# A change to a kernel

A Trainium2 kernel in raw Bass. Each change is traced through the code before it is run; then its result is given, and at the end why.

## The inputs

From the reference program:

~~~python
kernel_name = 'mk_adaln_ffn_d1_seqx_r8_3a8685'
~~~

The reference program's inputs, by name, type and shape:

~~~text
x: float32 [32, 32, 512]
itok_B_0_23: int32 [32]
L0_cond_W: float32 [512, 512]
L0_cond_b: float32 [512]
L0_cond_lora_As: float32 [32, 512, 16]
L0_cond_lora_Bs: float32 [32, 16, 512]
L0_ffn_router_w: float32 [512, 16]
L0_ffn_router_b: float32 [16]
L0_ffn_router_bias: float32 [16]
L0_ffn_ew1: float32 [16, 512, 128]
L0_ffn_eb1: float32 [16, 128]
L0_ffn_ew2: float32 [16, 512, 128]
L0_ffn_eb2: float32 [16, 128]
L0_ffn_ew3: float32 [16, 128, 512]
L0_ffn_eb3: float32 [16, 512]
L0_ffn_sw1: float32 [512, 256]
L0_ffn_sb1: float32 [256]
L0_ffn_sw2: float32 [512, 256]
L0_ffn_sb2: float32 [256]
L0_ffn_sw3: float32 [256, 512]
L0_ffn_sb3: float32 [512]
~~~

## The kernel

This version passes the check below. Parts that the changes do not touch are left out, as marked.

~~~python
from contextlib import ExitStack
import concourse.bass as bass
from concourse import mybir
F32 = mybir.dt.float32
F32R = mybir.dt.float32r
I32 = mybir.dt.int32
U32 = mybir.dt.uint32
BF16 = mybir.dt.bfloat16
ALU = mybir.AluOpType
ACT = mybir.ActivationFunctionType
AX = mybir.AxisListType
P = 128
SEQS, SEQ_LEN, DIM = 32, 32, 512
T = SEQS * SEQ_LEN
TILES = T // P
KC = DIM // P
SLOTS, RANK = 32, 16
LORA_SCALE = 32 / RANK
SEQ_PER_GROUP = P // RANK
COLS, QUARTER = 32, P // 32
GROUPS_L = SEQS * RANK // P
GT = T // GROUPS_L
E, INTER, SHARED = 16, 128, 256
GROUPS, PER_GROUP, LIM, K = 4, 4, 2, 2
PAIRS = 4
TOP = 8
BLOCKS = (K * T + E * (P - 1)) // P
FULL = K * T // P
BPAD = 32
W12 = KC * 2 * INTER
IC = SHARED // P
HALF = T // 2
XCHUNKS = GROUPS_L + 1
WARM_UP = 16
LOW_ON_PE = (5, 6, 7)
STACK = 96
BIG = 3.0e38
UNROLL = 4
AHEAD = UNROLL + 2
XT_RING = 4
EXPERTS_PER_LOAD = 4
ARENA_KIB = 180
LOOP_END = BLOCKS - BLOCKS % UNROLL
DRAINED = BLOCKS - LOOP_END
Y_RING = UNROLL
LOOP_AT, LEFT_AT, LOW_AT = range(BPAD, BPAD + 3)
STORED_AT, LOW_STORED_AT = BPAD + 4, BPAD + 4 + Y_RING
LOW_BLOCKS = (K * T - T) // P
# ... lines 49 to 52 left out
def program(nc, x, xT, seq_slot, condWT, cond_b, lora, router_w, router_b, router_bias,
            w12, b12, w3, b3s, sw12, sb12, sw3, out):
    xt_rows = nc.dram_tensor("xt_rows", (T, DIM), F32, kind="Internal").ap()
    y_rows = nc.dram_tensor("y_rows", (K * T + BLOCKS * P, DIM), F32, kind="Internal").ap()
    with ExitStack() as ctx:
        def sb(name, shape, dt=F32):
            return ctx.enter_context(nc.sbuf_tensor(name, shape, dt))
        def sem(name):
            return ctx.enter_context(nc.semaphore(name))
        bank = [ctx.enter_context(nc.psum_tensor(f"bank{i}", [P, 512], F32)) for i in range(8)]
        rw_raw = sb("rw_raw", [P, KC, E])
        rw_split = sb("rw_split", [P, KC, 2, E], F32R)
# ... lines 65 to 77 left out
        def at(kib, name, shape, dt=F32):
            return nc.alloc_sbuf_tensor_at(name, shape, dt, offset=arena_at + kib * 1024)
# ... lines 80 to 90 left out
        w3_sb = at(64, "w3_sb", [P, E * DIM])
        xtT_split = [(at(96, "xtT_h0", [P, KC, HALF], F32R), at(104, "xtT_l0", [P, KC, HALF], F32R)),
                     (at(112, "xtT_h1", [P, KC, HALF], F32R), at(120, "xtT_l1", [P, KC, HALF], F32R))]
        b12_sb = at(96, "b12_sb", [P, E * 2 * INTER])
        x_sb = at(112, "x_sb", [P, TILES, DIM])
        sw12_split = at(128, "sw12_h", [P, 2, KC, SHARED], F32R), at(136, "sw12_l", [P, 2, KC, SHARED], F32R)
        xgT_sb = at(128, "xgT_sb", [P, 2, KC, P])
        y_ring = at(132, "y_ring01", [P, 2, DIM]), at(176, "y_ring23", [P, 2, DIM])
        pre_sb = at(136, "pre_sb", [P, 2, 2 * INTER])
        gl_sb = at(138, "gl_sb", [P, 2, INTER])
        h_sb = at(139, "h_sb", [P, 2, INTER])
        hT_sb = at(140, "hT_sb", [P, 2, P])
        sw3_raw = at(144, "sw3_raw", [P, IC, DIM])
        sw3_split = at(148, "sw3_h", [P, IC, DIM], F32R), at(144, "sw3_l", [P, IC, DIM], F32R)
        xt_ring = at(148, "xt_ring01", [P, 2, DIM]), at(176, "xt_ring23", [P, 2, DIM])
        lora_raw = at(152, "lora_raw", [P, 2, 2 * DIM])
        loraA_sb = at(160, "loraA_sb", [P, 2, KC, P])
        loraB_split = at(168, "loraB_h", [P, 2, DIM], F32R), at(172, "loraB_l", [P, 2, DIM], F32R)
        onehot_off = at(152, "onehot_off", [P, K * TILES, P], F32R)
        hsT_sb = at(160, "hsT_sb", [P, IC, T])
        hsT_split = at(152, "hsT_h", [P, IC, T], F32R), at(160, "hsT_l", [P, IC, T], F32R)
        blk_tok = at(168, "blk_tok", [P, K * TILES, BPAD], F32R)
        blk_hit = at(172, "blk_hit", [P, K * TILES, BPAD])
        selpos = at(170, "selpos", [P, K, TILES, E])
        xg_sb = at(168, "xg_sb", [P, 4, DIM])
        sg_sb = at(176, "sg_sb", [P, 2, HALF])
        ident = sb("ident", [P, P])
        ones = sb("ones", [P, P])
        upper_b = sb("upper_b", [P, P], BF16)
        ones_b = sb("ones_b", [P, P], BF16)
        lmask = sb("lmask", [P, SEQ_PER_GROUP, SEQ_LEN])
        tri16 = sb("tri16", [P, E, E])
        cols_i = sb("cols_i", [P, P], I32)
        cols = sb("cols", [P, BPAD])
        part_i = sb("part_i", [P, 1], I32)
        part16_i = sb("part16_i", [P, 1], I32)
        part16 = sb("part16", [P, 1])
        slot_no_i = sb("slot_no_i", [P, BPAD], I32)
        both = sb("both", [2 * E, E])
        slot_i = sb("slot_i", [P, GROUPS_L], I32)
        slot_f = sb("slot_f", [P, GROUPS_L])
        slot_f2 = sb("slot_f2", [P, GROUPS_L])
        lora_row = sb("lora_row", [P, GROUPS_L], I32)
        lgT = sb("lgT", [2 * E, 2 * P])
        rb_col = sb("rb_col", [2 * E, 1])
        lgs = sb("lgs", [P, TILES, E])
        ex = sb("ex", [P, TILES, E])
        sc = sb("sc", [P, TILES, E])
        sc1 = sb("sc1", [P, TILES, E])
        best = sb("best", [P, TILES, TOP])
        best_at = sb("best_at", [P, TILES, TOP], U32)
        pick = sb("pick", [P, TILES, K], U32)
        val = sb("val", [P, K, TILES])
        tmp = sb("tmp", [P, TILES, E])
        red = sb("red", [P, TILES])
        red2 = sb("red2", [P, TILES])
# ... lines 147 to 152 left out
        base = sb("base", [P, E])
# ... lines 154 to 178 left out
        slot_no = sb("slot_no", [P, BPAD])
        seq_in, small_in, x_in, b12_in, sw3_in = (
            sem("seq_in"), sem("small_in"), sem("x_in"), sem("b12_in"), sem("sw3_in"))
        condW_in = [sem(f"condW_in{k}") for k in range(KC)]
        xT_in = [sem(f"xT_in{c}") for c in range(XCHUNKS)]
        sw12_in, experts_in = sem("sw12_in"), sem("experts_in")
        lora_in = [sem(f"lora_in{g}") for g in range(GROUPS_L)]
        condW_hi, condW_done, rw_hi, rw_done = sem("condW_hi"), sem("condW_done"), sem("rw_hi"), sem("rw_done")
        xT_hi, xT_done, sw12_hi, sw12_done = sem("xT_hi"), sem("xT_done"), sem("sw12_hi"), sem("sw12_done")
        loraA_copied, loraB_hi, loraB_done = (
            sem("loraA_copied"), sem("loraB_hi"), sem("loraB_done"))
        lhT_hi, lhT_done, xtT_hi, xtT_done = sem("lhT_hi"), sem("lhT_done"), sem("xtT_hi"), sem("xtT_done")
        pool_step, consts_ready = sem("pool_step"), sem("consts_ready")
        lora_row_ready = sem("lora_row_ready")
        loraA_turned, lh_done, lh_masked = sem("loraA_turned"), sem("lh_done"), sem("lh_masked")
        cond_done, xt_ready, xt_turned = sem("cond_done"), sem("xt_ready"), sem("xt_turned")
        xt_stored = [sem(f"xt_stored{s}") for s in range(XT_RING)]
        lgT_done, lgT_copied = sem("lgT_done"), sem("lgT_copied")
        logits_done, shifted, exp_done, dve_step = sem("logits_done"), sem("shifted"), sem("exp_done"), sem("dve_step")
        chosen_ready, counts_done, ranks_done, onehots_ready, slots_done = (
            sem("chosen_ready"), sem("counts_done"), sem("ranks_done"), sem("onehots_ready"), sem("slots_done"))
        hs_hi, hs_done, sw3_hi, sw3_done = sem("hs_hi"), sem("hs_done"), sem("sw3_hi"), sem("sw3_done")
        b3s_in, b3s_hi, b3s_done, gate_ones = sem("b3s_in"), sem("b3s_hi"), sem("b3s_done"), sem("gate_ones")
        ahead_read, low_known, low_stored = sem("ahead_read"), sem("low_known"), sem("low_stored")
# ... lines 203 to 218 left out
        def xT_place(g):
            return xT_raw2 if g == 2 else xT_raw[:, g % 3]
        def xt_place(i):
            return xt_ring[i % XT_RING // 2][:, i % 2, :]
        def y_place(s):
            return y_ring[s % Y_RING // 2][:, s % 2, :]
        def stored(eng, at, least):
            return [eng.value_load(eid[0:1, at + s:at + s + 1], min_val=16 * least // Y_RING,
                                   max_val=16 * -(-BLOCKS // Y_RING)) for s in range(Y_RING)]
        def cond_bank(i):
            return bank[(0, 1, 7)[i % 3]]
        def hidden_bank(u, m):
            return bank[((7, 0), (2, 3), (1, 5), (7, 6))[u][m]]
        def shared_bank(i):
            return bank[(7, 0, 1, 2, 3, 4, 5, 6)[i]]
        def low_tiles(first, i, n=1):
            return low_sb[:, bass.ds(first + i * DIM, n * DIM)]
        def low_at(eng):
            return eng.value_load(eid[0:1, LOW_AT:LOW_AT + 1], min_val=0, max_val=UPPER_W12)
        def last_group(eng):
            return eng.value_load(eid[0:1, LOOP_AT:LOOP_AT + 1], min_val=FULL - UNROLL, max_val=LOOP_END - UNROLL)
        def blocks_left(eng):
            return eng.value_load(eid[0:1, LEFT_AT:LEFT_AT + 1], min_val=0, max_val=DRAINED)
        def each_group(eng, first, top, group):
            with eng.Fori(first, FULL, UNROLL) as b:
                group(b)
            with eng.If(top >= FULL):
                with eng.Fori(FULL, LOOP_END, UNROLL) as b:
                    with eng.If(b < top + UNROLL):
                        group(b)
        def drained(eng, left, drain):
            for n in range(1, DRAINED + 1):
                with eng.If(left == n):
                    drain(n)
        def load_experts(eng, first, last, w_sb, w):
            n, width = min(EXPERTS_PER_LOAD, last - first), w.shape[-1]
            for e in range(first, last, n):
                eng.dma_start(w_sb[:, e * width:(e + n) * width].rearrange("p (e c) -> p e c", e=n),
                              w[e:e + n].rearrange("e p c -> p e c")).then_inc(experts_in, 16)
        def xT_chunk(c):
            return (0, slice(c, c + 1)) if c < 2 else (c - 1, slice(0, 2))
        block = ctx.enter_context(nc.Block())
        @block.sync
        def _(sp):
            sp.dma_start(slot_i[:], seq_slot).then_inc(seq_in, 16)
            def load_xT(c):
                g, tiles = xT_chunk(c)
                if c == 4:
                    sp.wait_ge(xT_done, 2)
                    sp.wait_ge(lh_done, 1)
                sp.dma_start(xT_place(g)[:, tiles],
                             xT.rearrange("(g i) p k t -> g p i k t", i=2)[g][:, tiles]).then_inc(xT_in[c], 16)
# ... lines 271 to 274 left out
            sp.dma_start(condb_sb[:], cond_b.partition_broadcast(P)).then_inc(small_in, 16)
            sp.dma_start(rw_raw[:], router_w).then_inc(small_in, 16)
            sp.dma_start(rb_col[:], router_b).then_inc(small_in, 16)
            sp.dma_start(rbias_sb[:], router_bias.partition_broadcast(P)).then_inc(small_in, 16)
            sp.dma_start(sb12_sb[:], sb12).then_inc(small_in, 16)
            sp.dma_start(b3s_raw[:], b3s).then_inc(b3s_in, 16)
            load_xT(3)
            sp.wait_ge(condW_done, KC)
            sp.dma_start(sw12_raw[:], sw12).then_inc(sw12_in, 16)
            sp.dma_start(sw3_raw[:], sw3).then_inc(sw3_in, 16)
            load_xT(4)
            for i in range(TILES):
                sp.wait_ge(xt_ready, i + 1)
                sp.dma_start(xt_rows[i * P:(i + 1) * P, :], xt_place(i)).then_inc(xt_stored[i % XT_RING], 16)
                if i % 2 == 1:
                    sp.wait_ge(cond_done, i + 1)
                    load_experts(sp, E // 2 + i - 1, E // 2 + i + 1, w12_sb, w12)
            sp.wait_ge(sw12_done, 2)
            sp.wait_ge(xT_done, XCHUNKS)
            load_experts(sp, 0, E, w3_sb, w3)
            sp.wait_ge(sh_up_done, IC)
            sp.dma_start(b12_sb[:], b12.partition_broadcast(P)).then_inc(b12_in, 16)
            sp.wait_ge(sh_up_done, 2 * IC)
            for i in range(TILES):
                sp.wait_ge(y_copied, UNROLL + i)
                sp.dma_start(x_sb[:, i, :], x[i * P:(i + 1) * P, :]).then_inc(x_in, 16)
            by_tile = y_rows[0:K * T, :].rearrange("(k i p) d -> k p i d", k=K, p=P)
            sp.wait_ge(low_known, 1)
            first = low_at(sp)
            low_counts = stored(sp, LOW_STORED_AT, LOW_BLOCKS)
            counts = stored(sp, STORED_AT, FULL)
# ... lines 306 to 322 left out
        @block.gpsimd
        def _(pool):
            pool.iota(part_i[:], pattern=[[0, 1]], base=0, channel_multiplier=1).then_inc(consts_ready, 1)
            pool.iota(cols_i[:], pattern=[[1, P]], base=0, channel_multiplier=0).then_inc(consts_ready, 1)
            pool.iota(slot_no_i[:], pattern=[[P, BPAD]], base=0, channel_multiplier=1).then_inc(consts_ready, 1)
            pool.memset(ident[:], 0.0).then_inc(pool_step, 1)
            pool.memset(lmask[:], LORA_SCALE).then_inc(pool_step, 1)
            pool.memset(ones[:], 1.0).then_inc(pool_step, 1)
            pool.memset(tri16[:], 1.0).then_inc(pool_step, 1)
            pool.memset(both[:], 0.0).then_inc(pool_step, 1)
            pool.wait_ge(pool_step, 5)
            pool.affine_select(out=ident[:], in_=ident[:], compare_op=ALU.not_equal, fill=1.0, base=0,
                               pattern=[[-1, P]], channel_multiplier=1).then_inc(consts_ready, 1)
            pool.affine_select(out=lmask[:], in_=lmask[:], compare_op=ALU.is_ge, fill=0.0, base=0,
                               pattern=[[-RANK, SEQ_PER_GROUP], [0, SEQ_LEN]],
                               channel_multiplier=1).then_inc(pool_step, 1)
            pool.wait_ge(pool_step, 6)
            pool.affine_select(out=lmask[:], in_=lmask[:], compare_op=ALU.is_ge, fill=0.0, base=RANK - 1,
                               pattern=[[RANK, SEQ_PER_GROUP], [0, SEQ_LEN]],
                               channel_multiplier=-1).then_inc(pool_step, 1)
            pool.wait_ge(pool_step, 7)
            pool.tensor_tensor(lmask[:, 0:QUARTER], lmask[:, 0:QUARTER], lmask[:, QUARTER:], ALU.add).then_inc(consts_ready, 1)
            def gather_lora(g):
                if g >= 2:
                    pool.wait_ge(loraA_turned, g - 1)
                    pool.wait_ge(loraB_done, g - 1)
                pool.indirect_dma_start(lora_raw[:, g % 2, :], None, lora,
                                        bass.IndirectOffsetOnAxis(ap=lora_row[:, g:g + 1], axis=0)).then_inc(lora_in[g], 16)
            pool.wait_ge(lora_row_ready, 1)
            gather_lora(0)
            gather_lora(1)
            for e in (0, E):
                pool.affine_select(out=both[:], in_=both[:], compare_op=ALU.not_equal, fill=1.0, base=-e,
                                   pattern=[[-1, E]], channel_multiplier=1).then_inc(pool_step, 1)
                pool.wait_ge(pool_step, 8 + e // E)
            pool.affine_select(out=upper_b[:], in_=ones[:], compare_op=ALU.is_gt, fill=0.0, base=0,
                               pattern=[[1, P]], channel_multiplier=-1).then_inc(consts_ready, 1)
            pool.tensor_copy(ones_b[:], ones[:]).then_inc(consts_ready, 1)
            pool.affine_select(out=tri16[:], in_=tri16[:], compare_op=ALU.is_gt, fill=0.0, base=0,
                               pattern=[[1, E], [-1, E]], channel_multiplier=0).then_inc(consts_ready, 1)
            gather_lora(2)
            gather_lora(3)
            pool.wait_ge(logits_done, PAIRS)
            pool.memset(gate[:], 0.0).then_inc(pool_step, 1)
            pool.wait_ge(pool_step, 10)
            pool.memset(gate[:, :, E:E + 1], 1.0).then_inc(gate_ones, 1)
            pool.memset(gate[:, :, 32 + E:32 + E + 1], 1.0).then_inc(gate_ones, 1)
            by_block = [P, K * TILES, BPAD]
            pool.wait_ge(blk_hit_ready, 1)
            pool.tensor_tensor(blk_tok[:], blk_hit[:], pair_row[:].unsqueeze(2).to_broadcast(by_block), ALU.mult
                               ).then_inc(blk_tok_ready, 1)
            pool.wait_ge(slot_tok_ready, 1)
            for s in range(XT_RING):
                pool.wait_ge(xt_stored[s], 16 * TILES // XT_RING)
            def gather(b):
                if b >= 4:
                    pool.wait_ge(xg_turned, b - 3)
                pool.indirect_dma_start(xg_sb[:, b % 4, :], None, xt_rows,
                                        bass.IndirectOffsetOnAxis(ap=slot_tok[:, b:b + 1], axis=0)
                                        ).then_inc(gathered[b % 4], 16)
            def scatter(b):
                pool.wait_ge(y_copied, b + 1)
                pool.indirect_dma_start(y_rows, bass.IndirectOffsetOnAxis(ap=slot_row[:, b:b + 1], axis=0),
                                        y_place(b), None).then_inc(y_scattered[b % Y_RING], 16)
            def group(g):
                for b in range(g * UNROLL, (g + 1) * UNROLL):
                    if b + AHEAD < BPAD:
                        gather(b + AHEAD)
                    scatter(b)
# ... lines 392 to 409 left out
        def _(act):
            def hi_xT(c):
                g, tiles = xT_chunk(c)
                act.wait_ge(xT_in[c], 16)
                act.copy(xT_split[g][0][:, tiles], xT_place(g)[:, tiles]).then_inc(xT_hi, 1)
            def hi_condW(k):
                act.wait_ge(condW_in[k], 16)
                act.copy(condW_split[0][:, k, :], condW_raw[:, k, :]).then_inc(condW_hi, 1)
            def hi_lora(g):
                act.wait_ge(loraA_turned, g + 1)
                if g >= 2:
                    act.wait_ge(lh_done, g - 1)
                act.copy(loraA_sb[:, g % 2], bank[5][:].rearrange("p (k r) -> p k r", k=KC)).then_inc(loraA_copied, 1)
                if g >= 2:
                    act.wait_ge(cond_done, 2 * g - 2)
                act.copy(loraB_split[0][:, g % 2], lora_raw[:, g % 2, DIM:2 * DIM]).then_inc(loraB_hi, 1)
            def hi_lhT(g):
                act.wait_ge(lh_masked, g + 1)
                if g >= 1:
                    act.wait_ge(cond_done, 2 * g)
                act.copy(lhT_split[0][:, 0:P], lhT_sb[:, 0:P]).then_inc(lhT_hi, 1)
            def hi_xtT(i):
                act.wait_ge(xt_turned, i + 1)
                n, t = i * P // HALF, i * P % HALF
                act.copy(xtT_split[n][0][:, :, t:t + P],
                         bank[2 + i % 2][:].rearrange("p (k t) -> p k t", k=KC)).then_inc(xtT_hi, 1)
            def exps(q):
                tiles = slice(2 * q, 2 * q + 2)
                act.wait_ge(shifted, q + 1)
                act.activation(ex[:, tiles], lgs[:, tiles], ACT.Exp).then_inc(exp_done, 1)
            def copy_lgT(q):
                act.wait_ge(lgT_done, q + 1)
                act.activation(lgT[:], bank[6][0:2 * E, 0:2 * P], ACT.Identity, bias=rb_col[:, 0:1]).then_inc(lgT_copied, 1)
            for k in (0, 1, 3):
                act.dma_start(condW_raw[:, k, :], condWT[k]).then_inc(condW_in[k], 16)
            hi_condW(0)
            hi_xT(0)
            for k in range(1, KC):
                hi_condW(k)
            hi_xT(1)
            hi_xT(2)
            hi_lora(0)
            hi_lhT(0)
            for i in range(TILES):
# ... lines 454 to 467 left out
                if i in (3, 4):
                    if i == 3:
                        act.wait_ge(sw12_in, 16)
                    act.copy(sw12_split[0][:, i - 3], sw12_raw[:, i - 3]).then_inc(sw12_hi, 1)
            copy_lgT(PAIRS - 1)
            exps(PAIRS - 1)
            for s in range(2, XT_RING):
                act.wait_ge(xt_stored[s], 16 * TILES // XT_RING)
            def gate_silu(u):
                act.wait_ge(sh_gate_done, u + 1)
                if u >= 2:
                    act.wait_ge(sh_hidden, u - 1)
                act.activation(sg_sb[:, u % 2, :], hidden_bank(u, 0)[:], ACT.Silu,
                               bias=sb12_sb[:, 0, u % IC:u % IC + 1]).then_inc(sh_silu, 1)
            def hi_hs(u):
                act.wait_ge(sh_hidden, u + 1)
                n, c = u // IC, u % IC
                act.copy(hsT_split[0][:, c, n * HALF:(n + 1) * HALF], hsT_sb[:, c, n * HALF:(n + 1) * HALF]).then_inc(hs_hi, 1)
            for u in range(3):
                gate_silu(u)
            act.wait_ge(slots_done, 1)
            hi_hs(0)
            hi_hs(1)
            for s in range(2):
                act.wait_ge(xt_stored[s], 16 * TILES // XT_RING)
            act.wait_ge(sw3_in, 16)
            act.copy(sw3_split[0][:], sw3_raw[:]).then_inc(sw3_hi, 1)
            hi_hs(2)
            act.wait_ge(b3s_in, 16)
            act.copy(b3s_split[:], b3s_raw[:]).then_inc(b3s_hi, 1)
            gate_silu(3)
            def copy_xgT(b, s):
                act.wait_ge(xg_turned, b + 1)
                act.copy(xgT_sb[:, s % 2], bank[s % 2][:].rearrange("p (k t) -> p k t", k=KC)).then_inc(xgT_copied, 1)
            def silu(b, s):
                act.wait_ge(pre_ready, b + 1)
                act.activation(gl_sb[:, s % 2, :], pre_sb[:, s % 2, 0:INTER], ACT.Silu).then_inc(act_ready, 1)
            def copy_hT(b, s):
                act.wait_ge(h_turned, b + 1)
                act.copy(hT_sb[:, s % 2, :], bank[4][:, 0:P]).then_inc(hT_copied, 1)
            def steps(b, s):
                copy_hT(b, s)
                copy_xgT(b + 2, s + 2)
                silu(b + 1, s + 1)
            act.wait_ge(sh_up_done, 2 * IC)
            copy_xgT(0, 0)
            copy_xgT(1, 1)
            for n in range(2):
                act.wait_ge(gateT_done, n + 1)
                act.copy(gateT[:, n * 512:(n + 1) * 512], bank[4 + n][0:STACK, :]).then_inc(gateT_copied, 1)
            silu(0, 0)
            hi_hs(3)
            act.wait_ge(eid_ready, 1)
            top = last_group(act)
            left = blocks_left(act)
            def group(b):
                for s in range(UNROLL):
                    steps(b + s, s)
            def drain(n):
                for s in range(n):
                    copy_hT(top + (UNROLL + s), s)
                    if s + 2 < n:
                        copy_xgT(top + (UNROLL + s + 2), s + 2)
                    if s + 1 < n:
                        silu(top + (UNROLL + s + 1), s + 1)
# ... lines 533 to 537 left out
        def _(dve):
            made = [0]
            def then(ins):
                made[0] += 1
                ins.then_inc(dve_step, 1)
                dve.wait_ge(dve_step, made[0])
            def over_tiles(ap, n=TILES):
                return ap.unsqueeze(1).to_broadcast([P, n, E])
            def over_experts(ap, n=TILES):
                return ap.unsqueeze(2).to_broadcast([P, n, E])
# ... lines 548 to 552 left out
            then(dve.tensor_scalar(slot_f2[:], slot_f[:], float(RANK), None, ALU.mult))
            dve.tensor_scalar(lora_row[:], slot_f2[:], part16[:, 0:1], None, ALU.add).then_inc(lora_row_ready, 1)
            then(dve.tensor_copy(cols[:], cols_i[:, 0:BPAD]))
            then(dve.tensor_copy(slot_no[:], slot_no_i[:]))
            then(dve.tensor_scalar(pair_row[:], slot_no[:, 0:K * TILES], float(-K * T), None, ALU.add))
            def rest(lo, whole, hi, made_sem):
                dve.tensor_tensor(lo, whole, hi.bitcast(F32), ALU.subtract).then_inc(made_sem, 1)
            def lo_condW(k):
                dve.wait_ge(condW_hi, k + 1)
                rest(condW_split[1][:, k, :], condW_raw[:, k, :], condW_split[0][:, k, :], condW_done)
            def lo_xT(c):
                g, tiles = xT_chunk(c)
                hi, lo = xT_split[g]
                dve.wait_ge(xT_hi, c + 1)
                rest(lo[:, tiles], xT_place(g)[:, tiles], hi[:, tiles], xT_done)
            def lo_lora(g):
                dve.wait_ge(loraB_hi, g + 1)
                rest(loraB_split[1][:, g % 2], lora_raw[:, g % 2, DIM:2 * DIM], loraB_split[0][:, g % 2], loraB_done)
            def mask_lh(g):
                dve.wait_ge(lh_done, g + 1)
                halves = "p (h t) -> p h t"
                dve.tensor_tensor(lhT_sb[:, 0:P].rearrange(halves, h=2),
                                  bank[4][:, 0:P // 2].unsqueeze(1).to_broadcast([P, 2, P // 2]),
                                  lmask[:, 0:QUARTER].rearrange("p q r -> p (q r)").rearrange(halves, h=2), ALU.mult
                                  ).then_inc(lh_masked, 1)
                dve.wait_ge(lhT_hi, g + 1)
                rest(lhT_split[1][:, 0:P], lhT_sb[:, 0:P], lhT_split[0][:, 0:P], lhT_done)
            def lo_xtT(i):
                dve.wait_ge(xtT_hi, i + 1)
                n, t = i * P // HALF, i * P % HALF
                rest(xtT_split[n][1][:, :, t:t + P], bank[2 + i % 2][:].rearrange("p (k t) -> p k t", k=KC),
                     xtT_split[n][0][:, :, t:t + P], xtT_done)
            lg = bank[6][:, 2 * P:3 * P].rearrange("p (i e) -> p i e", e=E)
            def shift_logits(q):
                tiles = slice(2 * q, 2 * q + 2)
                dve.wait_ge(logits_done, q + 1)
                then(dve.tensor_reduce(red[:, tiles], lg[:, tiles], AX.X, ALU.max))
                dve.tensor_tensor(lgs[:, tiles], lg[:, tiles], over_experts(red[:, tiles], 2), ALU.subtract).then_inc(shifted, 1)
            def choose(q):
                tiles = slice(2 * q, 2 * q + 2)
                dve.wait_ge(exp_done, q + 1)
                then(dve.tensor_reduce(red[:, tiles], ex[:, tiles], AX.X, ALU.add))
                then(dve.reciprocal(red2[:, tiles], red[:, tiles]))
                then(dve.tensor_tensor(tmp[:, tiles], ex[:, tiles], over_experts(red2[:, tiles], 2), ALU.mult))
                then(dve.tensor_tensor(sc[:, tiles], tmp[:, tiles], over_tiles(rbias_sb[:], 2), ALU.add))
                for i in range(2 * q, 2 * q + 2):
# ... lines 599 to 608 left out
                then(dve.tensor_tensor(sel[:, :, tiles], pick[:, tiles].rearrange("p i k -> p k i").unsqueeze(3).to_broadcast(by_pick),
                                       cols_i[:, 0:E].unsqueeze(1).unsqueeze(1).to_broadcast(by_pick), ALU.is_equal))
                dve.tensor_tensor(chosen[:, tiles], sel[:, 0, tiles], sel[:, 1, tiles], ALU.add).then_inc(chosen_ready, 1)
            lo_condW(0)
            lo_xT(0)
            for k in range(1, KC):
                lo_condW(k)
            lo_xT(1)
            lo_xT(2)
            lo_lora(0)
            dve.wait_ge(consts_ready, 5)
            mask_lh(0)
            dve.wait_ge(small_in, 16 * 5)
            dve.tensor_copy(rw_split[:, :, 0, :], rw_raw[:]).then_inc(rw_hi, 1)
            dve.wait_ge(rw_hi, 1)
            rest(rw_split[:, :, 1, :], rw_raw[:], rw_split[:, :, 0, :], rw_done)
            for i in range(TILES):
                dve.wait_ge(cond_done, i + 1)
                if i >= XT_RING:
                    dve.wait_ge(xt_stored[i % XT_RING], 16 * (i // XT_RING))
                dve.tensor_tensor(xt_place(i), cond_bank(i)[:], condb_sb[:], ALU.add).then_inc(xt_ready, 1)
                if i in (3, 5, 7):
                    shift_logits((i - 3) // 2)
# ... lines 632 to 644 left out
            def hidden(u):
                dve.wait_ge(sh_up_done, u + 1)
                dve.wait_ge(sh_silu, u + 1)
                n, c = u // IC, u % IC
                dve.scalar_tensor_tensor(out=hsT_sb[:, c, n * HALF:(n + 1) * HALF], in0=hidden_bank(u, 1)[:],
                                         scalar=sb12_sb[:, 1, c:c + 1], in1=sg_sb[:, u % 2, :],
                                         op0=ALU.add, op1=ALU.mult).then_inc(sh_hidden, 1)
            dve.wait_ge(consts_ready, 8)
            choose(PAIRS - 2)
# ... lines 654 to 669 left out
            NJ = K * TILES
# ... lines 671 to 682 left out
            then(dve.tensor_copy(slot_pair[:], bank[6][:, 0:BPAD]))
            dve.tensor_scalar(slot_tok[:], slot_pair[:], T - 1, None, ALU.bitwise_and).then_inc(slot_tok_ready, 1)
            dve.wait_ge(gate_ones, 2)
            twice = gate[:, :, 0:64].rearrange("p i (m c) -> p i m c", m=2)[:, :, :, 0:E].bitcast(F32R)
# ... lines 687 to 693 left out
            then(dve.tensor_scalar(nused[:], ends[0:1, E - 1:E], 1.0 / P, None, ALU.mult))
            dve.tensor_scalar(eid[0:1, LEFT_AT:LEFT_AT + 1], nused[:], DRAINED, None, ALU.bitwise_and).then_inc(left_ready, 1)
            then(dve.tensor_scalar(ngroups[:], nused[:], LOOP_END, None, ALU.bitwise_and))
            then(dve.tensor_copy(top_f[:], ngroups[:]))
# ... lines 698 to 720 left out
            def add_bias(b, s):
                e = dve.value_load(eid[0:1, bass.ds(b, 1)], min_val=0, max_val=E - 1)
                dve.wait_ge(a_done, b + 1)
                dve.tensor_tensor(pre_sb[:, s % 2, :], bank[2 + s % 2][:, 0:2 * INTER],
                                  b12_sb[:, bass.ds(e * (2 * INTER), 2 * INTER)], ALU.add).then_inc(pre_ready, 1)
            def times_up(b, s):
                dve.wait_ge(act_ready, b + 1)
                dve.tensor_tensor(h_sb[:, s % 2, :], gl_sb[:, s % 2, :], pre_sb[:, s % 2, INTER:], ALU.mult).then_inc(h_ready, 1)
            def copy_y(b, s):
                dve.wait_ge(y_done, b + 1)
                if not (isinstance(b, int) and b < Y_RING):
                    dve.wait_ge(y_scattered[s % Y_RING], (b - s % Y_RING) * (16 // Y_RING))
                dve.tensor_copy(y_place(s), bank[5 + s % 2][:]).then_inc(y_copied, 1)
            add_bias(0, 0)
            times_up(0, 0)
            def rest_hs(u):
                dve.wait_ge(hs_hi, u + 1)
                n, c = u // IC, u % IC
                unit = (slice(None), c, slice(n * HALF, (n + 1) * HALF))
                rest(hsT_split[1][unit], hsT_sb[unit], hsT_split[0][unit], hs_done)
            def rest_sw3(c):
                dve.wait_ge(sw3_hi, 1)
                rest(sw3_split[1][:, c, :], sw3_raw[:, c, :], sw3_split[0][:, c, :], sw3_done)
            def rest_b3s():
                dve.wait_ge(b3s_hi, 1)
                dve.tensor_tensor(b3s_split[32:64, :], b3s_raw[32:64, :], b3s_split[32:64, :].bitcast(F32), ALU.subtract
                                  ).then_inc(b3s_done, 1)
# ... lines 748 to 764 left out
            def group(b):
                for s in range(UNROLL):
                    add_bias(b + (s + 1), s + 1)
                    times_up(b + (s + 1), s + 1)
                    copy_y(b + s, s)
            def drain(n):
                for s in range(n):
                    if s + 1 < n:
                        add_bias(top + (UNROLL + s + 1), s + 1)
                        times_up(top + (UNROLL + s + 1), s + 1)
                    copy_y(top + (UNROLL + s), s)
# ... lines 776 to 778 left out
            def add_shared(i, last=False):
                dve.wait_ge(shared_done, i + 1)
                ins = dve.tensor_tensor(x_sb[:, i, :], x_sb[:, i, :], shared_bank(i)[:], ALU.add)
                if last:
                    ins.then_inc(acc_done, 1)
                else:
                    ins.then_inc(acc_shared, 1)
                    dve.wait_ge(acc_shared, i + 1)
            def add_low(i):
                then(dve.scalar_tensor_tensor(out=x_sb[:, i, :], in0=low_tiles(first, i), scalar=val[:, 0, i:i + 1],
                                              in1=x_sb[:, i, :], op0=ALU.mult, op1=ALU.add))
            def add_high(i, last=True):
                dve.wait_ge(high_in[i // 2], 16)
                ins = dve.scalar_tensor_tensor(out=x_sb[:, i, :], in0=high_sb[:, i, :], scalar=val[:, 1, i:i + 1],
                                               in1=x_sb[:, i, :], op0=ALU.mult, op1=ALU.add)
                if last:
                    ins.then_inc(acc_done, 1)
                else:
                    then(ins)
# ... lines 798 to 820 left out
        def _(pe):
            def product(out, a, b, start, stop):
                for n, (p, q) in enumerate(((0, 0), (0, 1), (1, 0))):
                    mm = pe.matmul(out, a[p], b[q], start=(start and n == 0), stop=(stop and n == 2))
                return mm
            def xT_tile(k, i):
                return [part[:, i % 2, k, :] for part in xT_split[i // 2]]
            def cond_w(i, first, last):
                if first == 0:
                    pe.wait_ge(xT_done, i + 1 if i < 2 else i // 2 + 2)
                    if i >= 3:
                        pe.wait_ge(xt_ready, i - 2)
                for k in range(first, last):
                    if i == 0:
                        pe.wait_ge(condW_done, k + 1)
                    product(cond_bank(i)[:], xT_tile(k, i), [part[:, k, :] for part in condW_split],
                            start=(k == 0), stop=False)
            def turn_lora(g):
                pe.wait_ge(lora_in[g], 16)
                for k in range(KC):
                    mm = pe.transpose(bank[5][:, k * P:(k + 1) * P], lora_raw[:, g % 2, k * P:(k + 1) * P], ident[:])
                mm.then_inc(loraA_turned, 1)
            def lora_h(g):
                pe.wait_ge(loraA_copied, g + 1)
                if g == 0:
                    pe.wait_ge(xT_in[0], 16)
                pe.wait_ge(xT_in[g + 1], 16)
                for k in range(KC):
                    for c in range(QUARTER):
                        cols, t = slice(c * COLS, (c + 1) * COLS), c % 2 * P // 2
                        mm = pe.matmul(bank[4][cols, 0:P // 2], loraA_sb[:, g % 2, k, cols],
                                       xT_place(g)[:, c // 2, k, t:t + P // 2], start=(k == 0), stop=(k == KC - 1))
                mm.then_inc(lh_done, 1)
            def cond_lora(g):
                pe.wait_ge(lhT_done, g + 1)
                pe.wait_ge(loraB_done, g + 1)
                for n, (p, q) in enumerate(((0, 0), (0, 1), (1, 0))):
                    for i in range(2 * g, 2 * g + 2):
                        rows = slice(i % 2 * P // 2, (i % 2 + 1) * P // 2)
                        mm = pe.matmul(cond_bank(i)[:], lhT_split[p][rows, 0:P], loraB_split[q][rows, g % 2, :],
                                       start=False, stop=(n == 2))
                        if n == 2:
                            mm.then_inc(cond_done, 1)
            def turn_xt(i):
                pe.wait_ge(xt_ready, i + 1)
                if i >= 2:
                    pe.wait_ge(xtT_done, i - 1)
                for k in range(KC):
                    mm = pe.transpose(bank[2 + i % 2][:, k * P:(k + 1) * P], xt_place(i)[:, k * P:(k + 1) * P], ident[:])
                mm.then_inc(xt_turned, 1)
            def logits_turned(q):
                pe.wait_ge(xtT_done, 2 * q + 2)
                if q >= 1:
                    pe.wait_ge(shifted, q)
                n, t = 2 * q * P // HALF, 2 * q * P % HALF
                for k in range(KC):
                    for part in range(2):
                        mm = pe.matmul(bank[6][0:2 * E, 0:2 * P], rw_split[:, k].rearrange("p m e -> p (m e)"),
                                       xtT_split[n][part][:, k, t:t + 2 * P],
                                       start=(k == 0 and part == 0), stop=(k == KC - 1 and part == 1))
                mm.then_inc(lgT_done, 1)
            def logits(q):
                if q == 0:
                    pe.wait_ge(pool_step, 9)
                pe.wait_ge(lgT_copied, q + 1)
                for i in range(2 * q, 2 * q + 2):
                    mm = pe.matmul(bank[6][:, 2 * P + i * E:2 * P + (i + 1) * E], lgT[:, (i % 2) * P:(i % 2 + 1) * P],
                                   both[0:2 * E, :], start=True, stop=True)
                mm.then_inc(logits_done, 1)
            def shared_up(u, parts=(0, 1), first=0, last=KC):
                n, c = u // IC, u % IC
                if u == 3 and first == 0 and parts[0] == 0:
                    pe.wait_ge(sh_hidden, 1)
                for m in parts:
                    if u == 3 and m == 1:
                        pe.wait_ge(slot_tok_ready, 1)
                    for k in range(first, last):
                        mm = product(hidden_bank(u, m)[:], [part[:, m, k, c * P:(c + 1) * P] for part in sw12_split],
                                     [part[:, k, :] for part in xtT_split[n]], start=(k == 0), stop=(k == KC - 1))
                    if last == KC:
                        mm.then_inc((sh_gate_done, sh_up_done)[m], 1)
# ... lines 902 to 939 left out
            shared_up(1, (0,))
            pe.wait_ge(chosen_ready, PAIRS)
            pe.wait_ge(consts_ready, 8)
            counts = bank[6][:, 3 * P:3 * P + E]
# ... lines 944 to 965 left out
            def turn_xg(b, s):
                pe.wait_ge(gathered[s % 4], ((b - s % 4) + 4) * 4)
                for k in range(KC):
                    mm = pe.transpose(bank[s % 2][:, k * P:(k + 1) * P], xg_sb[:, s % 4, k * P:(k + 1) * P], ident[:])
                mm.then_inc(xg_turned, 1)
            def expert_of(b):
                return pe.value_load(eid[0:1, bass.ds(b, 1)], min_val=0, max_val=E - 1)
            def up(b, s, e, first, last):
                if first == 0:
                    pe.wait_ge(xgT_copied, b + 1)
                for k in range(first, last):
                    mm = pe.matmul(bank[2 + s % 2][:, 0:2 * INTER], xgT_sb[:, s % 2, k, :],
                                   w12_sb[:, bass.ds(e * W12 + k * 2 * INTER, 2 * INTER)],
                                   start=(k == 0), stop=(k == KC - 1))
                if last == KC:
                    mm.then_inc(a_done, 1)
            def turn_h(b, s):
                if isinstance(b, int) and b == 0:
                    pe.wait_ge(gateT_copied, 2)
                    pe.wait_ge(sh_hidden, 4)
                pe.wait_ge(h_ready, b + 1)
                pe.transpose(bank[4][:, 0:P], h_sb[:, s % 2, :], ident[:]).then_inc(h_turned, 1)
            def down(b, s):
                e = expert_of(b)
                pe.wait_ge(hT_copied, b + 1)
                if not (isinstance(b, int) and b < 2):
                    pe.wait_ge(y_copied, b - 1)
                pe.matmul(bank[5 + s % 2][:], hT_sb[:, s % 2, :], w3_sb[:, bass.ds(e * DIM, DIM)],
                          start=True, stop=True).then_inc(y_done, 1)
            def steps(b, s):
                e = expert_of(b + 1)
                up(b + 1, s + 1, e, 0, KC // 2)
                turn_h(b, s)
                turn_xg(b + 2, s + 2)
                up(b + 1, s + 1, e, KC // 2, KC)
                down(b, s)
# ... lines 1002 to 1023 left out
            def group(b):
                for s in range(UNROLL):
                    steps(b + s, s)
            def drain(n):
                for s in range(n):
                    b = top + (UNROLL + s)
                    if s + 1 < n:
                        e = expert_of(b + 1)
                        up(b + 1, s + 1, e, 0, KC // 2)
                    turn_h(b, s)
                    if s + 2 < n:
                        turn_xg(b + 2, s + 2)
                    if s + 1 < n:
                        up(b + 1, s + 1, e, KC // 2, KC)
                    down(b, s)
# ... lines 1039 to 1062 left out
def kernel(x, itok_B_0_23, L0_cond_W, L0_cond_b, L0_cond_lora_As, L0_cond_lora_Bs, L0_ffn_router_w,
# ... lines 1064 to 1068 left out
    def chunks(w):
        w = np.asarray(w)
        return w.reshape(-1, P, w.shape[-1]).transpose(1, 0, 2)
    xf = np.asarray(x).reshape(T, DIM)
    w12 = np.concatenate([np.asarray(L0_ffn_ew1), np.asarray(L0_ffn_ew2)], axis=-1)
    w12 = w12.reshape(E, KC, P, 2 * INTER).transpose(0, 2, 1, 3).reshape(E, P, W12)
    b3s = np.concatenate([np.asarray(L0_ffn_eb3), np.asarray(L0_ffn_sb3)[None]], axis=0)
    b3s = np.tile(np.pad(b3s, ((0, 32 - E - 1), (0, 0))), (3, 1))
    laid = {
        "x": xf,
        "xT": xf.reshape(TILES, P, KC, P).transpose(0, 3, 2, 1),
        "seq_slot": np.repeat(np.asarray(itok_B_0_23), RANK).reshape(GROUPS_L, P).T,
        "condWT": np.asarray(L0_cond_W).T.reshape(KC, P, DIM),
        "cond_b": np.asarray(L0_cond_b),
        "lora": np.concatenate([np.asarray(L0_cond_lora_As).transpose(0, 2, 1),
                                np.asarray(L0_cond_lora_Bs)], axis=-1).reshape(SLOTS * RANK, 2 * DIM),
        "router_w": chunks(L0_ffn_router_w),
        "router_b": np.concatenate([np.asarray(L0_ffn_router_b), np.zeros(E, np.float32)])[:, None],
        "router_bias": np.asarray(L0_ffn_router_bias),
        "w12": w12,
        "b12": np.concatenate([np.asarray(L0_ffn_eb1), np.asarray(L0_ffn_eb2)], axis=-1).reshape(-1),
        "w3": np.asarray(L0_ffn_ew3),
        "b3s": b3s,
        "sw12": np.stack([chunks(L0_ffn_sw1), chunks(L0_ffn_sw2)], axis=1),
        "sb12": np.stack([np.asarray(L0_ffn_sb1).reshape(IC, P).T, np.asarray(L0_ffn_sb2).reshape(IC, P).T], axis=1),
        "sw3": chunks(L0_ffn_sw3),
    }
    nc = bacc.Bacc("TRN2", target_bir_lowering=False, num_devices=1)
    arrays, args = {}, []
    for name, a in laid.items():
        a = np.ascontiguousarray(a)
        arrays[f"in_{name}"] = a
        args.append(nc.dram_tensor(f"in_{name}", a.shape, mybir.dt.from_np(a.dtype), kind="ExternalInput").ap())
    args.append(nc.dram_tensor("out_0", (T, DIM), F32, kind="ExternalOutput").ap())
# ... lines 1103 to 1106 left out
~~~

## The check

Each version is built for the chip and then run in the instruction-level simulator with its race detector on. The run must end, and the outputs must be finite and agree with the reference within bounds. A version can fail by a data race, a semaphore race, a deadlock, NaN or inf, wrong values, a read of memory that it has not written, or a refusal by the build. The simulator fills memory that was never written with NaN and refuses most reads of bytes that still belong to an earlier tile.

## Change 1, to the kernel above

~~~diff
--- before.py
+++ after.py
@@ -100,6 +100,7 @@
         gl_sb = at(138, "gl_sb", [P, 2, INTER])
         h_sb = at(139, "h_sb", [P, 2, INTER])
         hT_sb = at(140, "hT_sb", [P, 2, P])
+        xtT_whole = at(144, "xtT_whole", [P, 2, KC, P])
         sw3_raw = at(144, "sw3_raw", [P, IC, DIM])
         sw3_split = at(148, "sw3_h", [P, IC, DIM], F32R), at(144, "sw3_l", [P, IC, DIM], F32R)
         xt_ring = at(148, "xt_ring01", [P, 2, DIM]), at(176, "xt_ring23", [P, 2, DIM])
@@ -126,13 +127,13 @@
         part16_i = sb("part16_i", [P, 1], I32)
         part16 = sb("part16", [P, 1])
         slot_no_i = sb("slot_no_i", [P, BPAD], I32)
-        both = sb("both", [2 * E, E])
+        both = sb("both", [P, E])
         slot_i = sb("slot_i", [P, GROUPS_L], I32)
         slot_f = sb("slot_f", [P, GROUPS_L])
         slot_f2 = sb("slot_f2", [P, GROUPS_L])
         lora_row = sb("lora_row", [P, GROUPS_L], I32)
-        lgT = sb("lgT", [2 * E, 2 * P])
-        rb_col = sb("rb_col", [2 * E, 1])
+        lgT = sb("lgT", [P, 2 * P])
+        rb_col = sb("rb_col", [P, 1])
         lgs = sb("lgs", [P, TILES, E])
         ex = sb("ex", [P, TILES, E])
         sc = sb("sc", [P, TILES, E])
@@ -185,8 +186,8 @@
         lora_in = [sem(f"lora_in{g}") for g in range(GROUPS_L)]
         condW_hi, condW_done, rw_hi, rw_done = sem("condW_hi"), sem("condW_done"), sem("rw_hi"), sem("rw_done")
         xT_hi, xT_done, sw12_hi, sw12_done = sem("xT_hi"), sem("xT_done"), sem("sw12_hi"), sem("sw12_done")
-        loraA_copied, loraB_hi, loraB_done = (
-            sem("loraA_copied"), sem("loraB_hi"), sem("loraB_done"))
+        loraA_copied, both_ready, xt_whole, loraB_hi, loraB_done = (
+            sem("loraA_copied"), sem("both_ready"), sem("xt_whole"), sem("loraB_hi"), sem("loraB_done"))
         lhT_hi, lhT_done, xtT_hi, xtT_done = sem("lhT_hi"), sem("lhT_done"), sem("xtT_hi"), sem("xtT_done")
         pool_step, consts_ready = sem("pool_step"), sem("consts_ready")
         lora_row_ready = sem("lora_row_ready")
@@ -281,7 +282,6 @@
             load_xT(3)
             sp.wait_ge(condW_done, KC)
             sp.dma_start(sw12_raw[:], sw12).then_inc(sw12_in, 16)
-            sp.dma_start(sw3_raw[:], sw3).then_inc(sw3_in, 16)
             load_xT(4)
             for i in range(TILES):
                 sp.wait_ge(xt_ready, i + 1)
@@ -292,6 +292,8 @@
             sp.wait_ge(sw12_done, 2)
             sp.wait_ge(xT_done, XCHUNKS)
             load_experts(sp, 0, E, w3_sb, w3)
+            sp.wait_ge(lgT_done, PAIRS)
+            sp.dma_start(sw3_raw[:], sw3).then_inc(sw3_in, 16)
             sp.wait_ge(sh_up_done, IC)
             sp.dma_start(b12_sb[:], b12.partition_broadcast(P)).then_inc(b12_in, 16)
             sp.wait_ge(sh_up_done, 2 * IC)
@@ -329,7 +331,7 @@
             pool.memset(lmask[:], LORA_SCALE).then_inc(pool_step, 1)
             pool.memset(ones[:], 1.0).then_inc(pool_step, 1)
             pool.memset(tri16[:], 1.0).then_inc(pool_step, 1)
-            pool.memset(both[:], 0.0).then_inc(pool_step, 1)
+            pool.memset(tmp[:], 0.0).then_inc(pool_step, 1)
             pool.wait_ge(pool_step, 5)
             pool.affine_select(out=ident[:], in_=ident[:], compare_op=ALU.not_equal, fill=1.0, base=0,
                                pattern=[[-1, P]], channel_multiplier=1).then_inc(consts_ready, 1)
@@ -351,10 +353,8 @@
             pool.wait_ge(lora_row_ready, 1)
             gather_lora(0)
             gather_lora(1)
-            for e in (0, E):
-                pool.affine_select(out=both[:], in_=both[:], compare_op=ALU.not_equal, fill=1.0, base=-e,
-                                   pattern=[[-1, E]], channel_multiplier=1).then_inc(pool_step, 1)
-                pool.wait_ge(pool_step, 8 + e // E)
+            pool.affine_select(out=tmp[:], in_=tmp[:], compare_op=ALU.not_equal, fill=1.0, base=0,
+                               pattern=[[-E, TILES], [-1, E]], channel_multiplier=1).then_inc(pool_step, 1)
             pool.affine_select(out=upper_b[:], in_=ones[:], compare_op=ALU.is_gt, fill=0.0, base=0,
                                pattern=[[1, P]], channel_multiplier=-1).then_inc(consts_ready, 1)
             pool.tensor_copy(ones_b[:], ones[:]).then_inc(consts_ready, 1)
@@ -364,7 +364,7 @@
             gather_lora(3)
             pool.wait_ge(logits_done, PAIRS)
             pool.memset(gate[:], 0.0).then_inc(pool_step, 1)
-            pool.wait_ge(pool_step, 10)
+            pool.wait_ge(pool_step, 9)
             pool.memset(gate[:, :, E:E + 1], 1.0).then_inc(gate_ones, 1)
             pool.memset(gate[:, :, 32 + E:32 + E + 1], 1.0).then_inc(gate_ones, 1)
             by_block = [P, K * TILES, BPAD]
@@ -433,13 +433,16 @@
                 n, t = i * P // HALF, i * P % HALF
                 act.copy(xtT_split[n][0][:, :, t:t + P],
                          bank[2 + i % 2][:].rearrange("p (k t) -> p k t", k=KC)).then_inc(xtT_hi, 1)
+                if i >= 2:
+                    act.wait_ge(lgT_done, i // 2)
+                act.copy(xtT_whole[:, i % 2], bank[2 + i % 2][:].rearrange("p (k t) -> p k t", k=KC)).then_inc(xt_whole, 1)
             def exps(q):
                 tiles = slice(2 * q, 2 * q + 2)
                 act.wait_ge(shifted, q + 1)
                 act.activation(ex[:, tiles], lgs[:, tiles], ACT.Exp).then_inc(exp_done, 1)
             def copy_lgT(q):
                 act.wait_ge(lgT_done, q + 1)
-                act.activation(lgT[:], bank[6][0:2 * E, 0:2 * P], ACT.Identity, bias=rb_col[:, 0:1]).then_inc(lgT_copied, 1)
+                act.activation(lgT[:], bank[6][:, 0:2 * P], ACT.Identity, bias=rb_col[:, 0:1]).then_inc(lgT_copied, 1)
             for k in (0, 1, 3):
                 act.dma_start(condW_raw[:, k, :], condWT[k]).then_inc(condW_in[k], 16)
             hi_condW(0)
@@ -490,8 +493,6 @@
             hi_hs(1)
             for s in range(2):
                 act.wait_ge(xt_stored[s], 16 * TILES // XT_RING)
-            act.wait_ge(sw3_in, 16)
-            act.copy(sw3_split[0][:], sw3_raw[:]).then_inc(sw3_hi, 1)
             hi_hs(2)
             act.wait_ge(b3s_in, 16)
             act.copy(b3s_split[:], b3s_raw[:]).then_inc(b3s_hi, 1)
@@ -517,6 +518,8 @@
                 act.copy(gateT[:, n * 512:(n + 1) * 512], bank[4 + n][0:STACK, :]).then_inc(gateT_copied, 1)
             silu(0, 0)
             hi_hs(3)
+            act.wait_ge(sw3_in, 16)
+            act.copy(sw3_split[0][:], sw3_raw[:]).then_inc(sw3_hi, 1)
             act.wait_ge(eid_ready, 1)
             top = last_group(act)
             left = blocks_left(act)
@@ -618,6 +621,9 @@
             lo_lora(0)
             dve.wait_ge(consts_ready, 5)
             mask_lh(0)
+            dve.wait_ge(pool_step, 8)
+            dve.tensor_reduce(both[:], tmp[:].rearrange("p j e -> p e j"), AX.X, ALU.add).then_inc(both_ready, 1)
+            dve.wait_ge(both_ready, 1)
             dve.wait_ge(small_in, 16 * 5)
             dve.tensor_copy(rw_split[:, :, 0, :], rw_raw[:]).then_inc(rw_hi, 1)
             dve.wait_ge(rw_hi, 1)
@@ -869,23 +875,22 @@
                     mm = pe.transpose(bank[2 + i % 2][:, k * P:(k + 1) * P], xt_place(i)[:, k * P:(k + 1) * P], ident[:])
                 mm.then_inc(xt_turned, 1)
             def logits_turned(q):
-                pe.wait_ge(xtT_done, 2 * q + 2)
+                pe.wait_ge(xt_whole, 2 * q + 2)
                 if q >= 1:
                     pe.wait_ge(shifted, q)
-                n, t = 2 * q * P // HALF, 2 * q * P % HALF
-                for k in range(KC):
-                    for part in range(2):
-                        mm = pe.matmul(bank[6][0:2 * E, 0:2 * P], rw_split[:, k].rearrange("p m e -> p (m e)"),
-                                       xtT_split[n][part][:, k, t:t + 2 * P],
-                                       start=(k == 0 and part == 0), stop=(k == KC - 1 and part == 1))
+                for i in range(2):
+                    for k in range(KC):
+                        mm = pe.matmul(bank[6][k * COLS:(k + 1) * COLS, i * P:(i + 1) * P],
+                                       rw_split[:, k].rearrange("p m e -> p (m e)").bitcast(F32), xtT_whole[:, i, k, :],
+                                       start=True, stop=True)
                 mm.then_inc(lgT_done, 1)
             def logits(q):
                 if q == 0:
-                    pe.wait_ge(pool_step, 9)
+                    pe.wait_ge(both_ready, 1)
                 pe.wait_ge(lgT_copied, q + 1)
                 for i in range(2 * q, 2 * q + 2):
                     mm = pe.matmul(bank[6][:, 2 * P + i * E:2 * P + (i + 1) * E], lgT[:, (i % 2) * P:(i % 2 + 1) * P],
-                                   both[0:2 * E, :], start=True, stop=True)
+                                   both[:], start=True, stop=True)
                 mm.then_inc(logits_done, 1)
             def shared_up(u, parts=(0, 1), first=0, last=KC):
                 n, c = u // IC, u % IC
@@ -1083,7 +1088,7 @@
         "lora": np.concatenate([np.asarray(L0_cond_lora_As).transpose(0, 2, 1),
                                 np.asarray(L0_cond_lora_Bs)], axis=-1).reshape(SLOTS * RANK, 2 * DIM),
         "router_w": chunks(L0_ffn_router_w),
-        "router_b": np.concatenate([np.asarray(L0_ffn_router_b), np.zeros(E, np.float32)])[:, None],
+        "router_b": np.concatenate([np.asarray(L0_ffn_router_b), np.zeros(P - E, np.float32)])[:, None],
         "router_bias": np.asarray(L0_ffn_router_bias),
         "w12": w12,
         "b12": np.concatenate([np.asarray(L0_ffn_eb1), np.asarray(L0_ffn_eb2)], axis=-1).reshape(-1),
~~~

### Trace

1. The hunks, in order.
 - `xtT_whole` is added at 144 KiB: 2*4*128*4 = 4096 bytes, ending at 148.
 - `both`, `lgT` and `rb_col` grow to 128 partitions.
 - Semaphores `both_ready` and `xt_whole` are added.
 - The `sw3_raw` load moves behind `lgT_done >= 4`.
 - Pool builds its mask in `tmp`. The two selects on `both` become one, and `pool_step` now ends at 9.
 - ACT adds a second copy per tile out of banks 2 and 3, and `copy_lgT` reads all of bank 6's partitions.
 - ACT's sw3 copy moves after `hi_hs(3)`.
 - DVE reduces `tmp` into `both`.
 - PE writes four quadrants of bank 6 in fp32. Its `xtT_done` wait becomes `xt_whole`, and `logits` waits on `both_ready`.
 - The host pads `router_b` to P.

2. The mask. The select tests p - 16j - e with j in 0..7 and e in 0..15, so `tmp[p,j,e]` is 1 exactly where p = 16j + e. The reduce over j gives `both[p,e]` = 1 where p mod 16 = e. The stationary columns are (m e), so row k*32 + m*16 + e has residue e. One fp32 matmul over 128 rows thus adds four k chunks and both weight parts. The bias is nonzero only on rows 0..15, so each logit gets it once. The values are right.

3. `pool_step`. Five memsets give 5, the lmask selects 6 and 7, and the tmp select 8. The wait for 7 precedes the tmp select, so only it makes 8. The gate memset comes after `logits_done >= 4` and makes 9, which matches `wait_ge(pool_step, 9)`. DVE waits for 8. The Pool path to 8 needs only `lora_row_ready`, which DVE raised earlier, so no cycle forms. `choose` writes `tmp` later on DVE, after the wait on `both_ready`.

4. Legality. Both matmul operands are fp32: `rw_split` through `bitcast(F32)` and `xtT_whole`. Output partitions start at 0, 32, 64 and 96 with 32 rows, as the column tiles need; `lora_h` has the same shape in bank 4. Does a second `start=True` in a quadrant harm the i = 0 result? The Trainium skill's PSUM page says such a matmul clears bits, not data, across the bank and written quadrants. Nothing here accumulates across i or k, and the logits in columns 256..383 are finished groups, so all data stays.

5. Bank 6 ordering. For q = 0, PE writes columns 0..255 on all 128 partitions, ACT copies after `lgT_done >= 1`, PE writes the logits after `lgT_copied >= 1`, and DVE reads after `logits_done >= 1`. For q = 1 PE waits for `shifted >= 1`, and for q = 3 for 3. ACT's wider read touches only rows written by k = 0..3, and the chain serialises the engines.

6. `xtT_whole` slots. Tile 0 fills slot 0 and tile 1 slot 1, then `xt_whole` = 2 lets `logits_turned(0)` go. Tile 2 waits for `lgT_done >= 1`, tile 3 for 1, tile 4 for 2, tile 7 for 3. Each reuse follows the last matmul reading the pair. First write: tile 0 follows `xt_ready`, raised by DVE after all `lo_condW` work, the condition under which the old sw3 load took these bytes. Last read: `lgT_done >= 4` precedes the new sw3 DMA.

7. sw3. ACT waits for `sw3_in` after `silu(0, 0)` and `hi_hs(3)`. SP reaches the DMA after w3 and `lgT_done >= 4`, neither of which needs ACT's sw3 copy. DVE's `rest_sw3` waits for `sw3_hi`; its call is left out, yet `add_bias(0, 0)` and `hidden` feed ACT's earlier waits and stand ahead of it. No cycle shows.

8. Do the weights still reach PE in time? `xt_whole >= 2` comes through `xt_turned` and `xt_ready`, and those DVE adds stand after both `rw_split` writes. `small_in` is ordered the same way, covering `rb_col` for ACT.

9. The removed `xtT_done` wait. `shared_up` reads `xtT_split` and has no `xtT_done` wait of its own. Tiles 0..3 need `xtT_done >= 4`; `turn_xt(5)` waits for 4. Tiles 4..7 need 8; `chosen_ready >= 4` is raised by DVE after `shift_logits(3)`, ahead of which `lo_xtT(7)` had to stand for the old logits to proceed. `shared_up(1, (0,))` writes bank 2, last read by `lo_xtT(6)`. `shifted >= 3` orders that read only if DVE issues it before `shift_logits(2)`. The deciding DVE and PE lines are left out, so this place stays open.

10. The added ACT read of banks 2 and 3. `turn_xt(i)` waits for `xtT_done >= i - 1`, which follows the hi copy of tile i-2 but not the whole copy. For i = 2 and 3 the whole copies are ordered if `logits_turned(0)` precedes, or if ACT issues them ahead of `hi_lhT`, whose result reaches `xt_ready` through `cond_lora`. The order of those calls is left out.

11. After `xtT_hi`, DVE's `lo_xtT` and ACT's second copy may read one bank together. The same PSUM page counts read against read as a collision on the chip. Data order is not broken by two reads, and whether the simulator's detector flags it is not stated. This is a real exposure.

12. Weighing. Arithmetic, counts, slots and the sw3 overlay all close. The riskiest new access is ACT's second read of bank 2 or 3; no printed line closes it fully, though the in-order chain through `cond_lora`, or through `logits_turned` and its `xt_whole` wait, might. If anything fails, it should be a race or bank conflict there, ahead of bank 2 in `shared_up(1, (0,))`. No printed line makes a failure certain, so a pass is somewhat more likely.

Verdict before the run: it passes the check (chance of passing: 62 in 100).

### Result

The version failed with a data race.

~~~text
PsumBankConflict: PSUM bank conflict (core 0): DVE READ(bank2) and the earlier Activation READ(bank2) both use PSUM bank 2, partitions 0-31, and nothing orders them: the earlier instruction is Activation instruction #17 and engine DVE is only synchronized with Activation instructions through #16.
Prior Instruction I-786 : ACT TensorCopy out=[dt.float32@xtT_whole_87_set:[[1024, 128], [1, 512]]] in=[dt.float32@bank2_set:[[512, 128], [1, 512]]]  update:S[xt_whole]++1
Current Instruction I-1110 : DVE TensorTensor wait:S[xtT_hi]>=1 out=[dt.float32r@xtT_l0_73_set:[[2048, 128], [512, 4], [1, 128]]] in=[dt.float32@bank2_set:[[512, 128], [1, 512]], dt.float32@xtT_h0_72_set:[[2048, 128], [512, 4], [1, 128]]] op=AluOpType.subtract  update:S[xtT_done]++1
~~~

## Trying a fix

Step 11 found it: ACT TensorCopy I-786 into `xtT_whole` and DVE I-1110, the `lo_xtT` subtract, both read bank 2. `xtT_hi` >= 1 covers Activation only through #16, while the copy is #17. DVE must also wait for `xt_whole`. Step 9's removed `xtT_done` wait likewise leaves PE unordered with `lo_xtT`.

~~~diff
--- before.py
+++ after.py
@@ -583,4 +583,5 @@
             def lo_xtT(i):
                 dve.wait_ge(xtT_hi, i + 1)
+                dve.wait_ge(xt_whole, i + 1)
                 n, t = i * P // HALF, i * P % HALF
                 rest(xtT_split[n][1][:, :, t:t + P], bank[2 + i % 2][:].rearrange("p (k t) -> p k t", k=KC),
@@ -877,4 +878,5 @@
             def logits_turned(q):
                 pe.wait_ge(xt_whole, 2 * q + 2)
+                pe.wait_ge(xtT_done, 2 * q + 2)
                 if q >= 1:
                     pe.wait_ge(shifted, q)
~~~

`xtT_done` now follows both ACT reads and the DVE read, so `turn_xt` may rewrite the bank, and PE regains its old order before `shared_up`. The new risk is a cycle: `lo_xtT(2)` now depends on `lgT_done` >= 1. No cycle forms if PE reaches `logits_turned(0)`, which waits only for tiles 0 and 1, before anything that needs `lo_xtT(2)`; its place is left out; `turn_xt(4)` certainly comes later. A fault in the moved sw3 copy could still show. A pass is more likely. Chance of passing: 77 in 100.

The patched version passed the check.

The run confirms that waiting for `xt_whole` in `lo_xtT` orders the two reads and that no deadlock follows; the patched version was not run on a chip. The place of `turn_xt(4)` is in left-out lines too, so "certainly" was not shown before the run; the pass bears it out, since `turn_xt(4)` ahead of `logits_turned(0)` would now deadlock. The PE wait was not tested alone: "leaves PE unordered with `lo_xtT`" was a guess at left-out lines, so its need is not proven.

## Why change 1 failed

The rule that decides the case is the check's: two engines that use one PSUM bank and the same 32 partitions need an order, even when both only read. In the original, ACT's only read of the bank in `hi_xtT` ended at `xtT_hi`, before DVE started, so that one wait was enough.

A chip can be harmed. The Trainium skill's PSUM page reports that a ScalarE read and a VectorE read that collide on one bank and quadrant mostly return wrong data. Overlap is likely for tile 0, since `xtT_hi` releases DVE just as ACT moves to its second copy; this was not run.

The trace in hindsight. Step 11 named the exact pair, cited the page on read against read and called it a real exposure, but it weakened this with "Data order is not broken by two reads" and left the detector as unknown. The page it cited also says that colliding reads mostly return wrong data. The printed lines give the pair no order, so only a wait among the left-out lines could have ordered it, and the message shows that none did.

Step 12 rightly named ACT's second read of bank 2 or 3 as the riskiest access. The chains that it offered to close it were those of step 10's `turn_xt` pair, not one for step 11's pair, and it still leaned to a pass.

Step 10's doubt was fair: in the failing version `xtT_done >= i - 1` does not itself cover the second copy. No run shows whether another chain did. In the patched version it does cover it, because `lo_xtT` waits for `xt_whole` before it raises `xtT_done`.

Step 9's open place, `lo_xtT(6)` reading bank 2 before `shared_up(1, (0,))` writes it, was not settled by a run either. The patched version puts the `xtT_done` wait back into `logits_turned`, beside the one for `xt_whole`.

To carry over. When a change adds a second read of a PSUM bank on one engine after the increment that releases another engine onto that bank, check that the second read is ordered with the other engine's access, by a release after it or by another wait; on the same 32 partitions, two reads by ScalarE and VectorE need an order as much as a read and a write do.
